# A change to a kernel

A Trainium2 kernel in raw Bass. Each change is traced through the code before it is run; then its result is given, and at the end why.

## The inputs

From the reference program:

~~~python
kernel_name = 'mk_decoder_postln_d1_seqx_r8_d5aff5'
~~~

The reference program's inputs, by name, type and shape:

~~~text
x: float32 [64, 64, 256]
ctx_2048: float32 [64, 64, 256]
mask_1xSxS2_ff0: float32 [1, 64, 64]
L0_attn_qkv: float32 [256, 768]
L0_attn_o_proj: float32 [256, 256]
L0_attn_gamma: float32 [256]
L0_attn_beta: float32 [256]
L0_xattn_Wq: float32 [256, 2048]
L0_xattn_bq: float32 [2048]
L0_xattn_Wk: float32 [256, 512]
L0_xattn_bk: float32 [512]
L0_xattn_Wv: float32 [256, 512]
L0_xattn_bv: float32 [512]
L0_xattn_Wo: float32 [2048, 256]
L0_xattn_qn_w: float32 [128]
L0_xattn_kn_w: float32 [128]
L0_ffn_gate_w: float32 [64, 256]
L0_ffn_gu_w: float32 [64, 128, 256]
L0_ffn_dp_w: float32 [64, 256, 64]
L0_ffn_sh_gate_w: float32 [64, 256]
L0_ffn_sh_up_w: float32 [64, 256]
L0_ffn_sh_down_w: float32 [256, 64]
L0_ffn_sh_gate1_w: float32 [1, 256]
~~~

## The kernel

This version passes the check below. Parts that the changes do not touch are left out, as marked.

~~~python
from collections import namedtuple
from contextlib import ExitStack
import concourse.bass as bass
from concourse import mybir
F32 = mybir.dt.float32
F32R = mybir.dt.float32r
BF16 = mybir.dt.bfloat16
I32 = mybir.dt.int32
U32 = mybir.dt.uint32
ALU = mybir.AluOpType
ACT = mybir.ActivationFunctionType
AX = mybir.AxisListType
P = 128
B, S, D = 64, 64, 256
C = D // P
N = B * S
TILES = N // P
HEADS, KV, HD = 16, 4, 128
PAIRS = HEADS // 2
# ... lines 20 to 27 stand in the diff
SLOT8, TOK, GATE = D, D + TOP_K, D + TOP_K + 1
REGION = 3072
MIDDLE = 15
# ... lines 31 to 39 left out
LN_EPS, RMS_EPS = 1e-5, 1e-6
# ... lines 41 to 43 left out
HI, LO = 0, 1
PASSES = ((HI, HI), (LO, HI), (HI, LO))
def decoder(nc, x, ctx, mask, qkv, o_proj, gamma, beta, wq, bq, wk, bk, wv, bv, wo, qn_w, kn_w, router, gate_up,
# ... lines 47 to 56 left out
    count = kept.enter_context(nc.sbuf_tensor("count", [P, EXPERTS], F32))
    jump = kept.enter_context(nc.sbuf_tensor("jump", [P, EXPERTS], F32))
    w8 = kept.enter_context(nc.sbuf_tensor("w8", [P, TILES, TOP_K], F32))
    attention = {name: nc.alloc_semaphore(name) for name in ATTENTION_SIGNALS}
    attention_phase(nc, attention, x, ctx, mask, qkv, o_proj, gamma, beta, wq, bq, wk, bk, wv, bv, wo, qn_w, kn_w,
# ... lines 62 to 72 left out
Tile = namedtuple("Tile", "n slot uses")
def wait_alone(eng, signal, count, held):
    eng.wait_ge(signal, count)
# ... lines 76 to 87 stand in the diff
qt_copied scored cross_masked cross_max cross_shifted cross_exp cross_sum cross_recip cross_probs cross_pt
cross_pt_copied cross_out ot_hi ot_lo cross_proj h2_done h2_stats h2_moments h2_var h2_rstd x2_normed x2_transposed
x2t_copied routed logits_copied top8 top_removed top_mask top_bias route_exp shared_exp route_kept route_sum
# ... lines 91 to 94 left out
""".split()
def attention_phase(nc, sig, x, ctx, mask, qkv, o_proj, gamma, beta, wq, bq, wk, bk, wv, bv, wo, qn_w, kn_w, router,
                    x1_d, slot_d, row_d, meta_d, count, jump):
# ... lines 98 to 104 stand in the diff
        o_w = sb("o_w", [P, C, D])
        router_w = sb("router_w", [P, C, EXPERTS + 1])
        stage_b = sb("stage_b", [P, HEADS * D])
# ... lines 108 to 113 left out
        identity = sb("identity", [P, P])
# ... lines 115 to 119 left out
        x_res = sb("x_res", [P, D])
# ... lines 121 to 123 left out
        x_rs = sb("x_rs", [P, 1])
        x_hat = sb("x_hat", [P, D])
        x_g = sb("x_g", [P, D])
# ... lines 127 to 143 stand in the diff
        h1_ve = sb("h1_ve", [P, 1])
        h1_rs = sb("h1_rs", [P, 1])
        x1 = sb("x1", [P, D])
        x1t = [sb(f"x1t{n}", [P, C, P], F32R) for n in (HI, LO)]
        ctx_in = sb("ctx_in", [P, C, P])
        x1_res = sb("x1_res", [P, D])
        ctxt = [sb(f"ctxt{n}", [P, C, P], F32R) for n in (HI, LO)]
# ... lines 151 to 158 left out
        q_work = sb("q_work", [P, 2 * QW])
        q2 = q_work[:, 0:QW].rearrange("p (h d) -> p h d", d=HD)
        q2s = q_work[:, QW:2 * QW].rearrange("p (h d) -> p h d", d=HD)
# ... lines 162 to 170 left out
        o2t = [sb(f"o2t{n}", [P, HEADS, P], F32R) for n in (HI, LO)]
# ... lines 172 to 178 left out
        x2t = sb("x2t", [P, C, P])
# ... lines 180 to 184 left out
        before = sb("before", [P, P], BF16)
# ... lines 186 to 203 left out
        bank_a, bank_b, bank_c, bank_d, bank_e = bank("bank_a", 2), bank("bank_b", 1), bank("bank_c", 2), \
            bank("bank_d", 2), bank("bank_e", 1)
        def split3(w):
            return w.rearrange("(c p) n -> p c n", p=P)
        def at(tile, stage, *which):
            if tile is not None:
                stage(tile.n, *which)
        def at_slot(tile, stage, *which):
            if tile is not None:
# ... lines 213 to 220 stand in the diff
        def pipeline(eng, step, until=TILES, ahead=None, middle=None):
            def peeled(i):
                step(*(Tile(i - k, (i - k) % 2, (i - k) // 2) if 0 <= i - k < TILES else None
# ... lines 224 to 228 left out
            def looped(low, high):
                with eng.Fori(low // 2, high // 2) as two:
# ... lines 231 to 242 left out
        def _(sp):
# ... lines 244 to 249 left out
            def load_x_residual(t):
                sp.wait_ge(sig["h1_done"], t)
                sp.dma_start(x_res[:, :], x[bass.ts(t, P), :]).then_inc(sig["x_res_loaded"], 16)
# ... lines 253 to 271 left out
            def more(t):
                return t is not None and not (isinstance(t, int) and t + 1 >= TILES)
# ... lines 274 to 284 left out
            for part, source in ((gamma_b, gamma), (beta_b, beta)):
                sp.dma_start(part[:, :], source.partition_broadcast(P)).then_inc(sig["norm_loaded"], 16)
            sp.dma_start(q_work[:, 0:C * 3 * D].rearrange("p (c n) -> p c n", c=C), split3(qkv))\
              .then_inc(sig["qkv_loaded"], 16)
            kv_stage = stage_b[:, 0:C * 2 * KW].rearrange("p (c n) -> p c n", c=C)
# ... lines 290 to 296 stand in the diff
                    k = min(8, n - first)
                    sp.dma_start(pages[:, first:first + k, :], zeros[:, :].unsqueeze(1).to_broadcast([P, k, XW]))\
                      .then_inc(sig["slots_cleared"], 16)
            def ahead(i):
                if i == 1:
                    sp.wait_ge(sig["wkv_lo"], 1)
                    sp.dma_start(stage_b[:, :].rearrange("p (h n) -> p h n", h=HEADS),
                                 wo.rearrange("(h p) n -> p h n", p=P)).then_inc(sig["wo_loaded"], 16)
# ... lines 305 to 314 left out
        def _(pool):
# ... lines 316 to 320 left out
            nc.gpsimd.memset(p1t[:, :], 1.0).then_inc(sig["order_made"], 1)
# ... lines 322 to 334 left out
            nc.gpsimd.affine_select(out=p1t[:, :], in_=p1t[:, :], compare_op=ALU.is_ge, fill=0.0,
                                    base=-1, pattern=[[1, P]], channel_multiplier=-1).then_inc(sig["order_made"], 1)
            pool.wait_ge(sig["order_made"], 2)
            nc.gpsimd.tensor_copy(before[:, :], p1t[:, :]).then_inc(sig["tables_made"], 1)
            nc.gpsimd.memset(identity[:, :], 0.0).then_inc(sig["identity_zeroed"], 1)
            nc.gpsimd.memset(causal[:, :], 0.0).then_inc(sig["causal_zeroed"], 1)
            pool.wait_ge(sig["identity_zeroed"], 1)
            nc.gpsimd.affine_select(out=identity[:, :], in_=identity[:, :], compare_op=ALU.not_equal, fill=1.0,
# ... lines 343 to 351 left out
            pool.wait_ge(sig["norm_loaded"], 32)
# ... lines 353 to 358 left out
            def power(done, out_, base, width, start, n1):
                pool.wait_ge(sig[start], n1)
# ... lines 361 to 367 left out
            def scale_x(t):
                pool.wait_ge(sig["x_hat"], t + 1)
                nc.gpsimd.tensor_tensor(x_g[:, :], x_hat[:, :], gamma_b[:, :], ALU.mult).then_inc(sig["x_scaled"], 1)
                pool.wait_ge(sig["x_scaled"], t + 1)
                nc.gpsimd.tensor_tensor(x_n[:, :], x_g[:, :], beta_b[:, :], ALU.add).then_inc(sig["x_normed"], 1)
# ... lines 373 to 377 left out
            def square_keys(t):
                pool.wait_ge(sig["k_biased"], t + 1)
                nc.gpsimd.tensor_tensor(k2s[:, :, :], k2[:, :, :], k2[:, :, :], ALU.mult).then_inc(sig["k_squared"], 1)
            def scale_queries(t):
                pool.wait_ge(sig["q_rstd"], 2 * t + 2)
                nc.gpsimd.tensor_tensor(q2s[:, half:, :], q2[:, half:, :],
                                        q2_rs[:, half:].unsqueeze(2).to_broadcast([P, half, HD]),
                                        ALU.mult).then_inc(sig["q_normed_b"], 1)
            def scale_keys(t):
                pool.wait_ge(sig["k_rstd"], t + 1)
                nc.gpsimd.tensor_tensor(k2s[:, :, :], k2[:, :, :], k2_rs[:, :].unsqueeze(2).to_broadcast([P, KV, HD]),
                                        ALU.mult).then_inc(sig["k_normed"], 1)
            def bias_values(t):
                if isinstance(t, int) and t == 0:
                    pool.wait_ge(sig["small_loaded"], 16 * SMALL)
                pool.wait_ge(sig["v2_copied"], t + 1)
                pool.wait_ge(sig["cross_out"], 2 * t)
                nc.gpsimd.tensor_tensor(flat(v2[:, :, :]), v2_new[:, :], bkv_b[:, KW:2 * KW], ALU.add)\
                    .then_inc(sig["v2_biased"], 1)
            def scatter(tile, k):
                t, slot, uses = tile
                if k == 0:
                    if isinstance(t, int) and t == 0:
# ... lines 401 to 428 left out
        def _(pe):
            def transpose_in(target, source):
                for c in range(C):
                    last = nc.tensor.transpose(target[:, c * P:(c + 1) * P], source[:, c * P:(c + 1) * P],
                                               identity[:, :])
                return last
            def product(target, left, right):
                for n, (a, b) in enumerate(PASSES):
                    for c in range(C):
                        last = nc.tensor.matmul(target, left[a][:, c, :], right(b, c), start=(n == 0 and c == 0),
                                                stop=(n == len(PASSES) - 1 and c == C - 1))
                return last
            def x_transpose(t):
                pe.wait_ge(sig["x_normed"], t + 1)
                pe.wait_ge(sig["qkt_copied"], t)
                transpose_in(bank_a[:, 0, :], x_n).then_inc(sig["xn_transposed"], 1)
            def self_project(t):
# ... lines 446 to 485 stand in the diff
            def query_project(t, g):
                if isinstance(t, int) and t == 0 and g == 0:
# ... lines 488 to 494 left out
                product(bank_c[:, g % 2, :], x1t, lambda b, c: wq_w[b][:, c, g * 512:(g + 1) * 512])\
                    .then_inc(sig["q_projected"], 1)
            def key_project(t):
                if isinstance(t, int) and t == 0:
# ... lines 499 to 501 left out
                product(bank_c[:, 0, :], ctxt, lambda b, c: wkv_w[b][:, c, 0:KW]).then_inc(sig["k_projected"], 1)
            def value_project(t):
                pe.wait_ge(sig["q_biased"], 4 * t + 4)
                product(bank_c[:, 1, :], ctxt, lambda b, c: wkv_w[b][:, c, KW:2 * KW]).then_inc(sig["v2_projected"], 1)
            def query_transpose(t, n):
# ... lines 507 to 512 left out
                for h in range(half):
                    last = nc.tensor.transpose(bank_c[:, h // 4, (h % 4) * P:(h % 4 + 1) * P], q2s[:, n * half + h, :],
                                               identity[:, :])
                last.then_inc(sig["q_transposed"], 1)
            def key_transpose(t):
                pe.wait_ge(sig["k_normed"], t + 1)
                if not (isinstance(t, int) and t < 2):
                    pe.wait_ge(sig["logits_copied"], t - 1)
                for g in range(KV):
                    last = nc.tensor.transpose(bank_e[:, 0, g * P:(g + 1) * P], k2s[:, g, :], identity[:, :])
                last.then_inc(sig["k_transposed"], 1)
            def cross_score(t):
                pe.wait_ge(sig["kt_copied"], t + 1)
                pe.wait_ge(sig["qt_copied"], 2 * t + 2)
                for n in range(2):
                    for p in range(PAIRS):
                        last = nc.tensor.matmul(bank_c[:, n, p * S:(p + 1) * S],
                                                q2t[:, n, 2 * p:2 * p + 2, :].rearrange("p h s -> p (h s)"),
                                                k2t[:, p // 2, n * S:(n + 1) * S], start=True, stop=True)
                    last.then_inc(sig["scored"], 1)
            def cross_probs_transpose(t):
                pe.wait_ge(sig["cross_probs"], t + 1)
                pe.wait_ge(sig["h2_done"], t)
                for p in range(PAIRS):
                    last = nc.tensor.transpose(bank_d[:, p // 4, (p % 4) * P:(p % 4 + 1) * P],
                                               s2[:, p, :, :].rearrange("p a b -> p (a b)"), identity[:, :])
                last.then_inc(sig["cross_pt"], 1)
            def cross_attend(t, m):
# ... lines 541 to 545 left out
                for g in range(2 * m, 2 * m + 2):
                    for n in range(2):
                        last = nc.tensor.matmul(bank_d[:, n, (g % 2) * 256:(g % 2 + 1) * 256],
                                                v2[n * S:(n + 1) * S, g, :], p2t[n * S:(n + 1) * S, 2 * g:2 * g + 2, :],
                                                start=True, stop=True)
                last.then_inc(sig["cross_out"], 1)
            def cross_output(t):
                if isinstance(t, int) and t == 0:
                    pe.wait_ge(sig["wo_lo"], 1)
                pe.wait_ge(sig["ot_lo"], 4 * t + 4)
                for n, (a, b) in enumerate(PASSES):
                    for h in range(HEADS):
                        last = nc.tensor.matmul(bank_d[:, 0, 0:D], o2t[a][:, h, :], wo_w[b][:, h, :],
                                                start=(n == 0 and h == 0),
                                                stop=(n == len(PASSES) - 1 and h == HEADS - 1))
                last.then_inc(sig["cross_proj"], 1)
# ... lines 562 to 566 left out
            def route_score(t):
                pe.wait_ge(sig["x2t_copied"], t + 1)
                for c in range(C):
                    last = nc.tensor.matmul(bank_e[:, 0, 0:EXPERTS + 1], x2t[:, c, :], router_w[:, c, :],
                                            start=(c == 0), stop=(c == C - 1))
                last.then_inc(sig["routed"], 1)
            def rank(t):
                if isinstance(t, int) and t == 0:
                    pe.wait_ge(sig["tables_made"], TABLES)
                pe.wait_ge(sig["top_mask"], t + 1)
                pe.wait_ge(sig["kt_copied"], min(t + 3, TILES) if isinstance(t, int) else t + 3)
# ... lines 578 to 580 left out
            def step(a, b, c, d, e, f):
                at(c, self_attend)
                at(d, query_transpose, 0)
# ... lines 584 to 590 stand in the diff
                at(b, self_score)
                at(f, rank)
# ... lines 593 to 600 left out
                at(c, query_project, 3)
                at(b, self_probs_transpose)
                at(d, cross_probs_transpose)
# ... lines 604 to 610 stand in the diff
            def copy(done, target, source, start, count):
                act.wait_ge(sig[start], count)
                nc.scalar.activation(target, source, ACT.Copy).then_inc(sig[done], 1)
            def self_exp(t):
                act.wait_ge(sig["self_bias"], t + 1)
                nc.scalar.activation(p1[:, :], s1[:, :], ACT.Exp, bias=s1_bias[:, :], scale=SELF_SCALE,
                                     accum_out=p1_sum[:, :]).then_inc(sig["self_exp"], 1)
                if isinstance(t, int) and t == 0:
                    copy("wq_hi", flat(wq_w[HI][:, :, :]), q_work[:, :], "wq_loaded", 16)
            def square_queries(t, g):
                act.wait_ge(sig["q_biased"], 4 * t + g + 1)
                nc.scalar.activation(q2s[:, 4 * g:4 * g + 4, :], q2[:, 4 * g:4 * g + 4, :], ACT.Square)\
# ... lines 623 to 640 stand in the diff
                act.wait_ge(sig["v2_projected"], t)
                copy("ctx_hi", flat(ctxt[HI][:, :, :]), flat(ctx_in[:, :, :]), "ctx_loaded", 16 * t + 16)
            def copy_values(t):
                act.wait_ge(sig["v2_biased"], t)
                copy("v2_copied", v2_new[:, :], bank_c[:, 1, :], "v2_projected", t + 1)
            def copy_cross_probs(t):
                copy("cross_pt_copied", flat(p2t[:, :, :]), flat(bank_d[:, :, :]), "cross_pt", t + 1)
            def copy_x2(t):
                act.wait_ge(sig["routed"], t)
                copy("x2t_copied", flat(x2t[:, :, :]), bank_e[:, 0, 0:D], "x2_transposed", t + 1)
            def copy_keys(t):
                if isinstance(t, int) and t == 0:
                    act.wait_ge(sig["key_scale"], 1)
                act.wait_ge(sig["k_transposed"], t + 1)
                nc.scalar.activation(flat(k2t[:, :, :]), bank_e[:, 0, :], ACT.Copy, scale=key_scale[:, :])\
                    .then_inc(sig["kt_copied"], 1)
            def copy_queries(t, n):
                copy("qt_copied", q2t[:, :, n * half:(n + 1) * half, :].rearrange("p b h s -> p h b s"),
                     flat(bank_c[:, :, :]).rearrange("p (h b s) -> p h b s", b=2, s=S), "q_transposed", 2 * t + n + 1)
# ... lines 660 to 663 left out
            def cross_out_high(t, m):
                for n in range(2):
                    copy("ot_hi", o2t[HI][:, m * half:(m + 1) * half, n * S:(n + 1) * S],
                         bank_d[:, n, :].rearrange("p (h s) -> p h s", s=S), "cross_out", 2 * t + m + 1)
            def route_exp(t):
                act.wait_ge(sig["top_bias"], t + 1)
                nc.scalar.activation(rexp[:, :], logits[:, 0:EXPERTS], ACT.Exp, bias=top_neg[:, :])\
                    .then_inc(sig["route_exp"], 1)
                nc.scalar.activation(sh_e[:, :], logits[:, EXPERTS:EXPERTS + 1], ACT.Exp, scale=-1.0)\
# ... lines 673 to 679 stand in the diff
                at(d, copy_queries, 1)
                at(e, cross_out_high, 1)
                at(c, x1_high)
# ... lines 683 to 690 left out
                at(b, copy_self_probs)
                at(d, copy_cross_probs)
                at(c, copy_values)
# ... lines 694 to 709 stand in the diff
            pipeline(act, step, ahead=ahead)
        @block.vector
        def _(dve):
# ... lines 713 to 724 stand in the diff
                    .then_inc(sig[done], 1)
            def x_moments(t):
                dve.wait_ge(sig["x_loaded"], 16 * t + 16)
                moments(x_in, x_stat, x_mv, x_ve, "x", t + 1)
# ... lines 729 to 735 stand in the diff
                if isinstance(t, int) and t == 1:
                    low("wo_lo", flat(wo_w[LO][:, :, :]), stage_b[:, :], flat(wo_w[HI][:, :, :]), "wo_hi", 1)
            def self_mask(t):
                dve.wait_ge(sig["self_scored"], t + 1)
                nc.vector.tensor_tensor(s1[:, :], bank_a[:, 1, 0:P], causal[:, :], ALU.add)\
                    .then_inc(sig["self_masked"], 1)
                dve.wait_ge(sig["self_masked"], t + 1)
                nc.vector.reduce_max(s1_max[:, :], s1[:, :], AX.X).then_inc(sig["self_max"], 1)
                dve.wait_ge(sig["self_max"], t + 1)
                nc.vector.tensor_scalar_mul(s1_bias[:, :], s1_max[:, :], -SELF_SCALE).then_inc(sig["self_bias"], 1)
# ... lines 746 to 762 stand in the diff
            def x1_low(t):
                low("x1_lo", flat(x1t[LO][:, :, :]), bank_b[:, 0, 0:D], flat(x1t[HI][:, :, :]), "x1_hi", t + 1)
            def ctx_low(t):
                low("ctx_lo", flat(ctxt[LO][:, :, :]), flat(ctx_in[:, :, :]), flat(ctxt[HI][:, :, :]), "ctx_hi", t + 1)
            def bias_keys(t):
                dve.wait_ge(sig["k_projected"], t + 1)
                nc.vector.tensor_tensor(flat(k2[:, :, :]), bank_c[:, 0, :], bkv_b[:, 0:KW], ALU.add)\
                    .then_inc(sig["k_biased"], 1)
            def mean_square(squares, ss, ve, name, n1):
                nc.vector.tensor_reduce(ss, squares, AX.X, ALU.add).then_inc(sig[name + "_sumsq"], 1)
                dve.wait_ge(sig[name + "_sumsq"], n1)
                nc.vector.tensor_scalar(ve, ss, 1.0 / HD, RMS_EPS, ALU.mult, ALU.add)\
                    .then_inc(sig[name + "_var"], 1)
# ... lines 776 to 778 left out
            def query_bias(t, g):
                dve.wait_ge(sig["q_projected"], 4 * t + g + 1)
                nc.vector.tensor_tensor(q_work[:, g * 512:(g + 1) * 512], bank_c[:, g % 2, :],
                                        bq_b[:, g * 512:(g + 1) * 512], ALU.add).then_inc(sig["q_biased"], 1)
# ... lines 783 to 786 left out
            def query_norm(t):
                dve.wait_ge(sig["q_rstd"], 2 * t + 1)
                nc.vector.tensor_tensor(q2s[:, 0:half, :], q2[:, 0:half, :],
                                        q2_rs[:, 0:half].unsqueeze(2).to_broadcast([P, half, HD]), ALU.mult)\
                    .then_inc(sig["q_normed_a"], 1)
            def cross_mask(t, n):
                dve.wait_ge(sig["scored"], 2 * t + n + 1)
                nc.vector.tensor_tensor(s2[:, :, n, :], bank_c[:, n, :].rearrange("p (a e) -> p a e", e=S),
                                        mask_t[:, :].unsqueeze(1).to_broadcast([P, PAIRS, S]), ALU.add)\
# ... lines 796 to 804 left out
            def cross_sum(t):
                dve.wait_ge(sig["cross_exp"], t + 1)
                nc.vector.tensor_reduce(s2_sum[:, :], rows, AX.X, ALU.add).then_inc(sig["cross_sum"], 1)
                dve.wait_ge(sig["cross_sum"], t + 1)
                nc.vector.reciprocal(s2_rec[:, :], s2_sum[:, :]).then_inc(sig["cross_recip"], 1)
            def cross_normalise(t):
                dve.wait_ge(sig["cross_recip"], t + 1)
                nc.vector.tensor_tensor(rows, rows, s2_rec[:, :].unsqueeze(2).to_broadcast([P, HEADS, S]),
                                        ALU.mult).then_inc(sig["cross_probs"], 1)
# ... lines 814 to 818 left out
            def x2_add(t):
                dve.wait_ge(sig["cross_proj"], t + 1)
                dve.wait_ge(sig["x1_res_loaded"], 16 * t + 16)
                nc.vector.tensor_tensor(h2[:, :], x1_res[:, :], bank_d[:, 0, 0:D], ALU.add).then_inc(sig["h2_done"], 1)
# ... lines 823 to 834 left out
            def route_choose(t):
                n1 = t + 1
                dve.wait_ge(sig["routed"], n1)
                nc.vector.tensor_copy(logits[:, :], bank_e[:, 0, 0:EXPERTS + 1]).then_inc(sig["logits_copied"], 1)
                wait_alone(dve, sig["logits_copied"], n1, sig["dve_held"])
                nc.vector.max(top[:, :], logits[:, 0:EXPERTS]).then_inc(sig["top8"], 1)
                dve.wait_ge(sig["top8"], n1)
# ... lines 842 to 844 left out
                dve.wait_ge(sig["top_removed"], n1)
                nc.vector.tensor_tensor(chosen[:, :], rest[:, :], logits[:, 0:EXPERTS], ALU.not_equal)\
                    .then_inc(sig["top_mask"], 1)
            def route_weigh(tile):
                t, slot, uses = tile
                n1 = t + 1
                dve.wait_ge(sig["top_mask"], n1)
                dve.wait_ge(sig["route_exp"], n1)
                nc.vector.tensor_tensor(rkept[:, :], rexp[:, :], chosen[:, :], ALU.mult).then_inc(sig["route_kept"], 1)
                dve.wait_ge(sig["shared_exp"], n1)
                nc.vector.tensor_scalar_add(sh_p[:, :], sh_e[:, :], 1.0).then_inc(sig["shared_plus"], 1)
                dve.wait_ge(sig["route_kept"], n1)
                nc.vector.tensor_reduce(rsum[:, :], rkept[:, :], AX.X, ALU.add).then_inc(sig["route_sum"], 1)
                dve.wait_ge(sig["shared_plus"], n1)
                nc.vector.reciprocal(xrow[slot][:, GATE:GATE + 1], sh_p[:, :]).then_inc(sig["shared_gate"], 1)
                dve.wait_ge(sig["route_sum"], n1)
                nc.vector.reciprocal(rrec[:, :], rsum[:, :]).then_inc(sig["route_recip"], 1)
                dve.wait_ge(sig["route_recip"], n1)
# ... lines 863 to 865 left out
            def mid_way():
# ... lines 867 to 879 left out
                for k in range(6):
                    dve.wait_ge(sig["mid_step"], 5 + k)
                    old, new, d = scan[k % 2], scan[1 - k % 2], 1 << k
                    nc.vector.tensor_tensor(new[:, EXPERTS:], old[:, EXPERTS:], old[:, EXPERTS - d:2 * EXPERTS - d],
                                            ALU.add).then_inc(sig["mid_step"], 1)
# ... lines 885 to 893 left out
            def place(tile):
                t, slot, uses = tile
                n1 = t + 1
# ... lines 897 to 900 left out
                dve.wait_ge(sig["ranked"], n1)
# ... lines 902 to 905 left out
                dve.wait_ge(sig["placed"], n1)
                if half_way:
# ... lines 908 to 910 left out
                    nc.vector.tensor_tensor(extra[:, :], beyond[:, :], jump[:, :], ALU.mult)                        .then_inc(sig["beyond_moved"], 1)
                    dve.wait_ge(sig["beyond_moved"], n2)
                    nc.vector.tensor_tensor(ranks[:, :], ranks[:, :], extra[:, :], ALU.add).then_inc(sig["moved"], 1)
# ... lines 914 to 916 left out
                wait_alone(dve, sig["slots_kept"], n1, sig["dve_held"])
# ... lines 918 to 951 left out
            def ahead(i):
                if i == 0:
                    dve.wait_ge(sig["causal_made"], 1)
                elif i == 2:
                    dve.wait_ge(sig["small_loaded"], 16 * SMALL)
# ... lines 957 to 972 left out
def expert_phase(nc, sig, gate_up, down, slot_d, row_d, meta_d, y_d, place_d, first_d, bound_d, count, jump, w8):
    with ExitStack() as stack:
        def sb(name, shape, dt=F32):
            return stack.enter_context(nc.sbuf_tensor(name, shape, dt))
        gu = sb("gu", [P, EPAIRS * 512 + 256])
        dp = sb("dp", [INNER, 2, EPAIRS, D])
        identity = sb("identity3", [P, P])
# ... lines 980 to 996 left out
        earlier = sb("earlier", [P, 3])
# ... lines 998 to 1027 left out
        target = [sb(f"target{n}", [P, 2], U32) for n in range(8)]
# ... lines 1029 to 1112 left out
        def _(pool):
            nc.gpsimd.memset(identity[:, :], 0.0).then_inc(sig["identity_zeroed3"], 1)
# ... lines 1115 to 1141 left out
        def _(pe):
# ... lines 1143 to 1160 left out
            def gate_and_up(s):
                if s == 0:
                    pe.wait_ge(sig["shared_in"], 48)
                if s == SHARED_STEPS:
                    pe.wait_ge(sig["weights_in"], 48 * (GROUPS - 1))
# ... lines 1166 to 1207 left out
        def _(act):
            def copy_x(s):
# ... lines 1210 to 1212 left out
                nc.scalar.activation(xt[s % 2][:, :, :, :].rearrange("p j c n -> p (j c n)"), bank_x[:, s % 2, :],
                                     ACT.Copy).then_inc(sig["x_copied"], 1)
# ... lines 1215 to 1235 left out
        def _(dve):
# ... lines 1237 to 1252 left out
            def table_scan(k):
# ... lines 1254 to 1256 left out
                nc.vector.tensor_tensor(new[:, EXPERTS:], old[:, EXPERTS:], old[:, EXPERTS - d:2 * EXPERTS - d],
                                        ALU.add).then_inc(sig["counted_up"], 1)
# ... lines 1259 to 1261 left out
            def table_find(c):
# ... lines 1263 to 1268 left out
                nc.vector.tensor_scalar(junk[:, 1, 0:EXPERTS // 2], scan[0][:, EXPERTS + 1::2], i, None, ALU.is_le,
                                        ALU.add, accum_out=pair[:, c:c + 1]).then_inc(sig["found"], 1)
# ... lines 1271 to 1286 left out
            def table_rows():
# ... lines 1288 to 1292 left out
                nc.vector.scalar_tensor_tensor(place[:, :, 0], pair[:, :], 512.0 - 2 * INNER, scaled[:, 0, :],
                                               ALU.mult, ALU.add).then_inc(sig["depth"], 1)
                nc.vector.scalar_tensor_tensor(place[:, :, 1], pair[:, :], float(D - 2 * EPAIRS * D), scaled[:, 1, :],
                                               ALU.mult, ALU.add).then_inc(sig["depth"], 1)
# ... lines 1297 to 1299 left out
                nc.vector.tensor_tensor(moved[:, :], far[:, :], jumped[:, :], ALU.mult).then_inc(sig["depth"], 1)
                nc.vector.tensor_tensor(skipped[:, :], far[:, :], depth[:, :], ALU.mult).then_inc(sig["depth"], 1)
            def table_starts():
                dve.wait_ge(sig["depth"], 13)
                nc.vector.scalar_tensor_tensor(back[:, :], depth[:, :], float(REGION // P), short[:, :], ALU.is_lt,
                                               ALU.mult).then_inc(sig["depth"], 1)
                nc.vector.scalar_tensor_tensor(bounds[:, 1, :], skipped[:, :], -float(P), held[:, :], ALU.mult, ALU.add)\
                    .then_inc(sig["depth"], 1)
                nc.vector.tensor_tensor(base_row[:, :], start[:, :], moved[:, :], ALU.add).then_inc(sig["depth"], 1)
# ... lines 1309 to 1316 left out
                nc.vector.tensor_tensor(rowi[:, :], first[:, :], base_row[:, :], ALU.add).then_inc(sig["depth"], 1)
                nc.vector.tensor_tensor(bounds[:, 0, :], first[:, :], base_row[:, :], ALU.add).then_inc(sig["depth"], 1)
# ... lines 1319 to 1359 left out
            def gate_inner(s):
# ... lines 1361 to 1363 left out
                nc.vector.tensor_tensor(inter[s % 2][:, :, :], silu[s % 2][:, :, :],
                                        bank_g[:, s % 2, 0:2 * P].rearrange("p (j x) -> p j x", j=2)[:, :, INNER:],
                                        ALU.mult).then_inc(sig["gated"], 1)
            def copy_y(s):
# ... lines 1368 to 1374 left out
                for j in range(2):
                    last = nc.vector.scalar_tensor_tensor(y[s % 4][:, j, :], bank_y[:, s % 2, j * D:(j + 1) * D],
                                                          x_in[s % 8][:, j, GATE:GATE + 1], x_in[s % 8][:, j, 0:D],
                                                          ALU.mult, ALU.add)
                last.then_inc(sig["y_copied"], 1)
            def find_weights(n):
# ... lines 1381 to 1394 left out
                else:
                    dve.wait_ge(sig["w_kept"], t + 1)
                    nc.vector.tensor_reduce(w8[:, t, :], w_match[:, :, :], AX.X, ALU.add).then_inc(sig["w_summed"], 1)
# ... lines 1398 to 1426 left out
def combine_phase(nc, sig, y_d, w8, out):
    with ExitStack() as stack:
        def sb(name, shape, dt=F32):
            return stack.enter_context(nc.sbuf_tensor(name, shape, dt))
        LOADS = 3
        AHEAD = 2
        BY_DVE = TOP_K - AHEAD
# ... lines 1434 to 1438 left out
        stat = sb("stat", [P, 2, 6])
        mv = sb("mv", [P, 4, 2])
        ve = sb("ve", [P, 4])
# ... lines 1442 to 1477 left out
        def _(act):
            def weigh(t):
# ... lines 1480 to 1482 left out
                for n in range(AHEAD):
                    nc.scalar.activation(weighed[t % 4][:, n, :], rows[t % LOADS][:, BY_DVE + n, :], ACT.Copy,
                                         scale=w8[:, t, BY_DVE + n:BY_DVE + n + 1]).then_inc(sig["weighed"], 1)
# ... lines 1486 to 1496 left out
        def _(dve):
            def add(t, k):
# ... lines 1499 to 1508 left out
            def stats(t):
                dve.wait_ge(sig["summed"], BY_DVE * (t + 1))
                nc.vector.bn_stats(stat[:, t % 2, :], total[t % 4][:, :]).then_inc(sig["stats"], 1)
            def moments(t):
                dve.wait_ge(sig["stats"], t + 1)
                nc.vector.bn_aggr(mv[:, t % 4, :], stat[:, t % 2, :]).then_inc(sig["moments"], 1)
            def spread(t):
                dve.wait_ge(sig["moments"], t + 1)
                nc.vector.tensor_scalar_add(ve[:, t % 4:t % 4 + 1], mv[:, t % 4, 1:2], LN_EPS).then_inc(sig["var"], 1)
            def norm(t):
# ... lines 1519 to 1521 left out
                nc.vector.tensor_scalar(result[t % 4][:, :], total[t % 4][:, :], mv[:, t % 4, 0:1],
                                        rs[:, t % 4:t % 4 + 1], ALU.subtract, ALU.mult).then_inc(sig["normed"], 1)
# ... lines 1524 to 1571 left out
~~~

## The check

Each version is built for the chip and then run in the instruction-level simulator with its race detector on. The run must end, and the outputs must be finite and agree with the reference within bounds. A version can fail by a data race, a semaphore race, a deadlock, NaN or inf, wrong values, a read of memory that it has not written, or a refusal by the build. The simulator fills memory that was never written with NaN and refuses most reads of bytes that still belong to an earlier tile.

## Change 1, to the kernel above

~~~diff
--- before.py
+++ after.py
@@ -20,8 +20,6 @@
 QW, KW = HEADS * HD, KV * HD
 EXPERTS, INNER, TOP_K = 64, 64, 8
 EPAIRS = EXPERTS // 2 + 1
-GROUP = 3
-GROUPS = EPAIRS // GROUP
 GROUP = 3
 GROUPS = EPAIRS // GROUP
 XW = 272
@@ -76,12 +74,12 @@
     eng.sem_inc(held)
 ATTENTION_SIGNALS = """
 dve_held sp_held
-norm_loaded qkv_loaded wkv_loaded wq_loaded wo_loaded small_loaded
+norm_loaded qkv_loaded o_loaded fused_turned fused_copied fused_made wkv_loaded wq_loaded wo_loaded small_loaded
 qkv_hi qkv_lo wkv_hi wkv_lo wq_hi wq_lo wo_hi wo_lo
 key_scale_a key_scale constants identity_zeroed identity_made causal_zeroed causal_half causal_made
 x_loaded x_res_loaded x1_res_loaded x1_stored x_stats x_moments x_var x_rstd x_hat x_scaled x_normed xn_transposed
-xn_hi xn_lo qk_projected v_projected qk_copied v_copied qk_transposed qkt_copied self_scored self_masked self_max
-self_bias self_exp self_recip self_probs self_pt self_pt_copied self_out self_ot self_proj h1_done h1_stats h1_moments h1_var
+xn_hi xn_full xn_lo qk_projected qk_copied qk_transposed qkt_copied self_scored self_masked self_max
+self_bias self_exp self_recip self_pt self_pt_copied self_proj h1_done h1_stats h1_moments h1_var
 h1_rstd x1_normed x1_transposed x1_hi x1_lo
 ctx_loaded ctx_hi ctx_lo k_projected v2_projected k_biased v2_copied v2_biased k_squared k_sumsq k_var k_rstd
 k_normed k_transposed kt_copied q_projected q_biased q_squared q_sumsq q_var q_rstd q_normed_a q_normed_b q_transposed
@@ -98,7 +96,7 @@
     with ExitStack() as stack:
         def sb(name, shape, dt=F32):
             return stack.enter_context(nc.sbuf_tensor(name, shape, dt))
-        qkv_w = [sb(f"qkv_w{n}", [P, C, 3 * D], F32R) for n in (HI, LO)]
+        qkv_w = [sb(f"qkv_w{n}", [P, C, 2 * D], F32R) for n in (HI, LO)]
         wq_w = [sb(f"wq_w{n}", [P, C, QW], F32R) for n in (HI, LO)]
         wkv_w = [sb(f"wkv_w{n}", [P, C, 2 * KW], F32R) for n in (HI, LO)]
         wo_w = [sb(f"wo_w{n}", [P, HEADS, D], F32R) for n in (HI, LO)]
@@ -127,17 +125,16 @@
         x_n = sb("x_n", [P, D])
         xnt = [sb(f"xnt{n}", [P, C, P], F32R) for n in (HI, LO)]
         qk = sb("qk", [P, 2 * D])
-        v = sb("v", [P, D])
-        qkt = sb("qkt", [P, 2 * C, P])
+        v = qk[:, D:2 * D]
+        tt = sb("tt", [P, C, P])
+        xnf = sb("xn_full", [P, C, P])
         s1 = sb("s1", [P, P])
         s1_max = sb("s1_max", [P, 1])
         s1_bias = sb("s1_bias", [P, 1])
         p1 = sb("p1", [P, P])
         p1_sum = sb("p1_sum", [P, 1])
         p1_rec = sb("p1_rec", [P, 1])
-        p1n = sb("p1n", [P, P])
         p1t = sb("p1t", [P, P])
-        o1t = sb("o1t", [P, C, P])
         h1 = sb("h1", [P, D])
         h1_stat = sb("h1_stat", [P, 6])
         h1_mv = sb("h1_mv", [P, 2])
@@ -213,8 +210,10 @@
                 stage(tile, *which)
         def flat(a):
             return a.rearrange("p a b -> p (a b)")
+        qkv_stage = q_work[:, 0:C * 3 * D].rearrange("p (c n) -> p c n", c=C)
+        turned = [q_work[:, (3 + n) * 2 * D:(4 + n) * 2 * D].rearrange("p (k n) -> p k n", k=C) for n in range(3)]
         half = HEADS // 2
-        SMALL = 9
+        SMALL = 8
         LAG = 5
         FIRST = LAG + 1
         TABLES = 7
@@ -290,7 +289,7 @@
             sp.dma_start(kv_stage[:, :, 0:KW], split3(wk)).then_inc(sig["wkv_loaded"], 16)
             sp.dma_start(kv_stage[:, :, KW:2 * KW], split3(wv)).then_inc(sig["wkv_loaded"], 16)
             sp.dma_start(ctx_in[:, :, :], ctx[:, :, 0:P]).then_inc(sig["ctx_loaded"], 16)
-            sp.wait_ge(sig["qkv_lo"], 1)
+            sp.wait_ge(sig["fused_made"], 1)
             sp.dma_start(q_work[:, :].rearrange("p (c n) -> p c n", c=C), split3(wq)).then_inc(sig["wq_loaded"], 16)
             def clear(pages, n):
                 for first in range(0, n, 8):
@@ -446,40 +445,26 @@
                 if isinstance(t, int) and t == 0:
                     pe.wait_ge(sig["qkv_lo"], 1)
                 pe.wait_ge(sig["xn_lo"], t + 1)
-                product(bank_a[:, 1, :], xnt, lambda b, c: qkv_w[b][:, c, 0:2 * D]).then_inc(sig["qk_projected"], 1)
-                product(bank_a[:, 0, 0:D], xnt, lambda b, c: qkv_w[b][:, c, 2 * D:3 * D])\
-                    .then_inc(sig["v_projected"], 1)
+                product(bank_a[:, 1, :], xnt, lambda b, c: qkv_w[b][:, c, :]).then_inc(sig["qk_projected"], 1)
             def self_transpose(t):
                 pe.wait_ge(sig["qk_copied"], t + 1)
-                pe.wait_ge(sig["v_copied"], t + 1)
-                for c in range(2 * C):
+                for c in range(C):
                     last = nc.tensor.transpose(bank_a[:, 0, c * P:(c + 1) * P], qk[:, c * P:(c + 1) * P],
                                                identity[:, :])
                 last.then_inc(sig["qk_transposed"], 1)
             def self_score(t):
                 pe.wait_ge(sig["qkt_copied"], t + 1)
                 for c in range(C):
-                    last = nc.tensor.matmul(bank_a[:, 1, 0:P], qkt[:, c, :], qkt[:, C + c, :], start=(c == 0),
+                    last = nc.tensor.matmul(bank_a[:, 1, 0:P], tt[:, c, :], xnf[:, c, :], start=(c == 0),
                                             stop=(c == C - 1))
                 last.then_inc(sig["self_scored"], 1)
             def self_probs_transpose(t):
-                pe.wait_ge(sig["self_probs"], t + 1)
+                pe.wait_ge(sig["self_exp"], t + 1)
                 pe.wait_ge(sig["x1_lo"], t)
-                nc.tensor.transpose(bank_b[:, 0, 0:P], p1n[:, :], identity[:, :]).then_inc(sig["self_pt"], 1)
+                nc.tensor.transpose(bank_b[:, 0, 0:P], p1[:, :], identity[:, :]).then_inc(sig["self_pt"], 1)
             def self_attend(t):
                 pe.wait_ge(sig["self_pt_copied"], t + 1)
-                for c in range(C):
-                    last = nc.tensor.matmul(bank_b[:, 0, c * P:(c + 1) * P], v[:, c * P:(c + 1) * P], p1t[:, :],
-                                            start=True, stop=True)
-                last.then_inc(sig["self_out"], 1)
-            def self_output(t):
-                if isinstance(t, int) and t == 0:
-                    pe.wait_ge(sig["small_loaded"], 16 * SMALL)
-                pe.wait_ge(sig["self_ot"], t + 1)
-                for c in range(C):
-                    last = nc.tensor.matmul(bank_b[:, 0, 0:D], o1t[:, c, :], o_w[:, c, :], start=(c == 0),
-                                            stop=(c == C - 1))
-                last.then_inc(sig["self_proj"], 1)
+                nc.tensor.matmul(bank_b[:, 0, 0:D], p1t[:, :], v, start=True, stop=True).then_inc(sig["self_proj"], 1)
             def x1_transpose(t):
                 pe.wait_ge(sig["x1_normed"], t + 1)
                 transpose_in(bank_b[:, 0, :], x1).then_inc(sig["x1_transposed"], 1)
@@ -584,7 +569,6 @@
                 at_slot(f, x2_transpose)
                 at(b, self_project)
                 at(f, route_score)
-                at(c, self_output)
                 at(b, self_transpose)
                 at(d, key_transpose)
                 at(d, query_transpose, 1)
@@ -604,7 +588,26 @@
                 at(c, key_project)
                 at(c, value_project)
                 at(d, cross_attend, 0)
+            def fuse():
+                pe.wait_ge(sig["qkv_loaded"], 16)
+                for n, target in enumerate((bank_c[:, 0, :], bank_c[:, 1, :], bank_d[:, 0, :])):
+                    for k in range(C):
+                        for c in range(C):
+                            last = nc.tensor.transpose(target[:, k * D + c * P:k * D + (c + 1) * P],
+                                                       qkv_stage[:, c, n * D + k * P:n * D + (k + 1) * P], identity[:, :])
+                    last.then_inc(sig["fused_turned"], 1)
+                pe.wait_ge(sig["fused_copied"], 3)
+                pe.wait_ge(sig["o_loaded"], 16)
+                for c in range(C):
+                    for k in range(C):
+                        nc.tensor.matmul(bank_d[:, c, 0:D], turned[0][:, k, c * P:(c + 1) * P], turned[1][:, k, :],
+                                         start=(k == 0), stop=(k == C - 1))
+                    for k in range(C):
+                        last = nc.tensor.matmul(bank_d[:, c, D:2 * D], turned[2][:, k, c * P:(c + 1) * P], o_w[:, k, :],
+                                                start=(k == 0), stop=(k == C - 1))
+                last.then_inc(sig["fused_made"], 1)
             pe.wait_ge(sig["identity_made"], 1)
+            fuse()
             pipeline(pe, step)
         @block.scalar
         def _(act):
@@ -623,18 +626,15 @@
                     .then_inc(sig["q_squared"], 1)
             def x_high(t):
                 copy("xn_hi", flat(xnt[HI][:, :, :]), bank_a[:, 0, 0:D], "xn_transposed", t + 1)
+                copy("xn_full", flat(xnf[:, :, :]), bank_a[:, 0, 0:D], "xn_transposed", t + 1)
                 if isinstance(t, int) and t == 1:
                     copy("wo_hi", flat(wo_w[HI][:, :, :]), stage_b[:, :], "wo_loaded", 16)
             def copy_qk(t):
                 copy("qk_copied", qk[:, :], bank_a[:, 1, :], "qk_projected", t + 1)
-            def copy_v(t):
-                copy("v_copied", v[:, :], bank_a[:, 0, 0:D], "v_projected", t + 1)
             def copy_qkt(t):
-                copy("qkt_copied", flat(qkt[:, :, :]), bank_a[:, 0, :], "qk_transposed", t + 1)
+                copy("qkt_copied", flat(tt[:, :, :]), bank_a[:, 0, 0:D], "qk_transposed", t + 1)
             def copy_self_probs(t):
                 copy("self_pt_copied", p1t[:, :], bank_b[:, 0, 0:P], "self_pt", t + 1)
-            def copy_self_out(t):
-                copy("self_ot", flat(o1t[:, :, :]), bank_b[:, 0, 0:D], "self_out", t + 1)
             def x1_high(t):
                 copy("x1_hi", flat(x1t[HI][:, :, :]), bank_b[:, 0, 0:D], "x1_transposed", t + 1)
             def ctx_high(t):
@@ -673,7 +673,6 @@
                     .then_inc(sig["shared_exp"], 1)
             def step(a, b, c, d, e, f):
                 at(b, copy_qk)
-                at(b, copy_v)
                 at(f, route_exp)
                 at(b, copy_qkt)
                 at(d, copy_keys)
@@ -694,16 +693,19 @@
                 at(d, cross_out_high, 0)
                 at(e, copy_x2)
                 at(c, copy_queries, 0)
-                at(b, copy_self_out)
-            copy("qkv_hi", flat(qkv_w[HI][:, :, :]), q_work[:, 0:C * 3 * D], "qkv_loaded", 16)
+            act.dma_start(o_w[:, :, :], split3(o_proj)).then_inc(sig["o_loaded"], 16)
             for part, source in ((bq_b[:, :], bq), (bkv_b[:, 0:KW], bk), (bkv_b[:, KW:2 * KW], bv)):
                 act.dma_start(part, source.partition_broadcast(P)).then_inc(sig["small_loaded"], 16)
             for n in range(2):
                 act.dma_start(mask_t[n * S:(n + 1) * S, :], mask).then_inc(sig["small_loaded"], 16)
             act.dma_start(qn_c[:, :], qn_w.rearrange("(p a) -> p a", a=1)).then_inc(sig["small_loaded"], 16)
             act.dma_start(kn_c[:, :], kn_w.rearrange("(p a) -> p a", a=1)).then_inc(sig["small_loaded"], 16)
-            act.dma_start(o_w[:, :, :], split3(o_proj)).then_inc(sig["small_loaded"], 16)
             act.dma_start(router_w[:, :, :], split3(router)).then_inc(sig["small_loaded"], 16)
+            for n, source in enumerate((bank_c[:, 0, :], bank_c[:, 1, :], bank_d[:, 0, :])):
+                act.wait_ge(sig["fused_turned"], n + 1)
+                nc.scalar.activation(flat(turned[n]), source, ACT.Copy, scale=0.5 if n == 2 else 1.0)\
+                    .then_inc(sig["fused_copied"], 1)
+            copy("qkv_hi", flat(qkv_w[HI][:, :, :]), flat(bank_d[:, :, :]), "fused_made", 1)
             def ahead(i):
                 if i == 0:
                     copy("wkv_hi", flat(wkv_w[HI][:, :, :]), stage_b[:, 0:C * 2 * KW], "wkv_loaded", 32)
@@ -713,12 +715,12 @@
             def low(done, target, source, high, ready, count):
                 dve.wait_ge(sig[ready], count)
                 nc.vector.tensor_tensor(target, source, high.bitcast(F32), ALU.subtract).then_inc(sig[done], 1)
-            def moments(source, stat, mv, ve, name, n1):
+            def moments(source, stat, mv, ve, name, n1, eps=LN_EPS):
                 nc.vector.bn_stats(stat[:, :], source[:, :]).then_inc(sig[name + "_stats"], 1)
                 wait_alone(dve, sig[name + "_stats"], n1, sig["dve_held"])
                 nc.vector.bn_aggr(mv[:, :], stat[:, :]).then_inc(sig[name + "_moments"], 1)
                 dve.wait_ge(sig[name + "_moments"], n1)
-                nc.vector.tensor_scalar_add(ve[:, :], mv[:, 1:2], LN_EPS).then_inc(sig[name + "_var"], 1)
+                nc.vector.tensor_scalar_add(ve[:, :], mv[:, 1:2], eps).then_inc(sig[name + "_var"], 1)
             def normalise(done, target, source, mv, rs, name, n1):
                 dve.wait_ge(sig[name + "_rstd"], n1)
                 nc.vector.tensor_scalar(target, source[:, :], mv[:, 0:1], rs[:, :], ALU.subtract, ALU.mult)\
@@ -729,7 +731,7 @@
             def x_norm(t):
                 normalise("x_hat", x_hat[:, :], x_in, x_mv, x_rs, "x", t + 1)
                 if isinstance(t, int) and t == 0:
-                    low("qkv_lo", flat(qkv_w[LO][:, :, :]), q_work[:, 0:C * 3 * D], flat(qkv_w[HI][:, :, :]),
+                    low("qkv_lo", flat(qkv_w[LO][:, :, :]), flat(bank_d[:, :, :]), flat(qkv_w[HI][:, :, :]),
                         "qkv_hi", 1)
             def x_low(t):
                 low("xn_lo", flat(xnt[LO][:, :, :]), bank_a[:, 0, 0:D], flat(xnt[HI][:, :, :]), "xn_hi", t + 1)
@@ -746,17 +748,16 @@
             def self_normalise(t):
                 dve.wait_ge(sig["self_exp"], t + 1)
                 nc.vector.reciprocal(p1_rec[:, :], p1_sum[:, :]).then_inc(sig["self_recip"], 1)
-                dve.wait_ge(sig["self_recip"], t + 1)
-                nc.vector.tensor_scalar_mul(p1n[:, :], p1[:, :], p1_rec[:, :]).then_inc(sig["self_probs"], 1)
                 if isinstance(t, int) and t == 0:
                     low("wq_lo", flat(wq_w[LO][:, :, :]), q_work[:, :], flat(wq_w[HI][:, :, :]), "wq_hi", 1)
             def x1_add(t):
                 dve.wait_ge(sig["self_proj"], t + 1)
                 dve.wait_ge(sig["x_res_loaded"], 16 * t + 16)
-                nc.vector.scalar_tensor_tensor(h1[:, :], x_res[:, :], 2.0, bank_b[:, 0, 0:D], ALU.mult, ALU.add)\
+                dve.wait_ge(sig["self_recip"], t + 1)
+                nc.vector.scalar_tensor_tensor(h1[:, :], bank_b[:, 0, 0:D], p1_rec[:, :], x_res[:, :], ALU.mult, ALU.add)\
                     .then_inc(sig["h1_done"], 1)
                 dve.wait_ge(sig["h1_done"], t + 1)
-                moments(h1, h1_stat, h1_mv, h1_ve, "h1", t + 1)
+                moments(h1, h1_stat, h1_mv, h1_ve, "h1", t + 1, LN_EPS / 4)
             def x1_norm(t):
                 dve.wait_ge(sig["x1_stored"], 16 * t)
                 normalise("x1_normed", x1[:, :], h1, h1_mv, h1_rs, "h1", t + 1)
~~~

### Trace

1. Hunks in order.
- Constants: a duplicate GROUP/GROUPS pair goes.
- Signals: o_loaded, fused_turned, fused_copied, fused_made and xn_full come; v_projected, v_copied, self_probs, self_out and self_ot go.
- qkv_w shrinks to [P,2,512].
- v becomes qk[:,256:512]; tt and xnf [P,2,128] are new; qkt, p1n and o1t go.
- qkv_stage is q_work[0:1536]; turned[n] is q_work[1536+512n:2048+512n]; SMALL goes from 9 to 8.
- SP: the wq load into q_work waits on fused_made.
- PE: one product into bank_a[1]; C transposes; the score reads tt and xnf; p1 is transposed directly; self_attend is one matmul; self_output goes.
- PE step drops self_output.
- PE fuse() runs before the pipeline and uses bank_c and bank_d.
- ACT x_high gains a copy bank_a[0] to xnf; copy_v and copy_self_out go.
- ACT step drops copy_v.
- ACT prologue: step drops copy_self_out; o_w loads on o_loaded; three turned copies; qkv_hi reads bank_d.
- DVE: moments takes eps; qkv_lo reads bank_d; normalisation moves into x1_add, with eps/4.

2. turned[n][p,k,d] = W_n[d, k*128+p], times 0.5 for n = 2. The first matmul pair gives bank_d[:,c,0:D] = rows c*128.. of Wq Wk^T; the second gives 0.5 Wv Wo. So qk holds T = xn Wq Wk^T and v = 0.5 xn Wv Wo. The score tt^T xnf = T xn^T = Q K^T. self_attend gives p1 v, unnormalised, and h1 = (p1 v)*p1_rec + x_res, which is half of the old 2x + attention. Halving h1 quarters the variance, and `LN_EPS / 4` matches. Values agree.

3. Groups in bank_d[:,c]. The group on columns 0:256 ends before the second `start=(k == 0)` on 256:512. The Trainium skill, "PSUM — Partial Sum Buffer", states that a first matmul clears bits and leaves data, so the finished first half survives. Each output is 256 fp32 columns inside one bank.

4. fuse() ordering. PE waits for identity_made and qkv_loaded 16, then writes bank_c[0], bank_c[1] and bank_d[0]. fused_turned reaches 1, 2, 3 on the last transpose of each bank. ACT copy n waits for n+1 and reads a bank that PE has finished. PE rewrites bank_d[0] only after `fused_copied` 3. turned spans 1536:3072 of 4096 columns, clear of qkv_stage. Every operand is F32, and turned is written before it is read.

5. q_work reuse. The wq DMA overwrites all of q_work after fused_made 1. That increment sits on the last matmul, and matmuls complete in program order, so every read of turned has ended. The ACT writes into turned ended before fused_copied 3. This is closed by `sp.wait_ge(sig["fused_made"], 1)`.

6. bank_d readers. qkv_hi (ACT) waits for fused_made; qkv_lo (DVE) waits for qkv_hi 1, so the two never overlap. PE's next write to bank_d comes after self_project(0), which waits for qkv_lo 1. bank_c's next write follows fused_copied 3 in the same way.

7. small_loaded count: 3 biases + 2 mask halves + qn + kn + router = 8 DMAs, 128 = 16*SMALL. The removed self_output carried PE's only printed wait on small_loaded. route_score reads router_w later; it is reached through x2t_copied, downstream of DVE, whose `ahead` waits on small_loaded at i == 2. The order holds through that chain.

8. The new copy in x_high. Both ACT copies read bank_a[:,0,0:D] and wait only for xn_transposed t+1. The first increments xn_hi, the second xn_full. On DVE, `low("xn_lo", flat(xnt[LO]...), bank_a[:, 0, 0:D], ..., "xn_hi", t + 1)` waits only for xn_hi. For t = 0: PE raises xn_transposed to 1, ACT copies into xnt[HI] and raises xn_hi to 1, and ACT's next instruction, the xn_full copy, already has its wait met and starts. The same increment releases DVE's subtract, which reads the same bank and all four quadrants. Does anything separate the two? The printed x_low has no wait on xn_full, and the diff adds no wait on xn_full anywhere; the name is new, so unchanged lines cannot wait on it. The same happens for t = 15 (xn_hi 16) and t = 31 (xn_hi 32). The Trainium skill, "PSUM — Partial Sum Buffer", states that a ScalarE read and a VectorE read of one bank and quadrant together raise a collision, reads against reads included. Before the change ACT had finished with the bank when xn_hi fired. Now the two reads are unordered on every tile: a PSUM bank conflict.

9. The same copy against PE. self_transpose(t) rewrites bank_a[0] after `qk_copied` t+1. copy_qk(t) follows x_high(t) on ACT, since it needs qk_projected t+1, which needs xn_lo and so xn_hi. That order rests on ACT's FIFO queue, not on an xn_full wait. self_score(t) reads xnf after qkt_copied t+1, likewise a later ACT instruction. The dropped v_copied wait guarded a bank_a[0] use that no longer exists.

10. xnf overwrite. x_high(t+1) writes xnf after xn_transposed t+2. x_transpose(t+1) waits on `qkt_copied` t+1, the same count that self_score(t) waits on. Whether x_transpose stands after self_score in PE's step is in lines left out.

11. v inside qk. self_attend(t) reads qk[:,256:512] as the first item of the step, before self_project(t+1) in the same step. copy_qk(t+1) writes qk after qk_projected t+2, which completes after that matmul. Closed by PE order.

12. p1, p1_sum, p1_rec. self_exp(t+1) writes p1 after self_bias t+2, behind self_score(t+1), which PE issues after self_probs_transpose(t) of the previous step. p1_sum is read by the reciprocal of tile t; the place of self_normalise in DVE's step is left out. x1_add waits for self_recip t+1 before using p1_rec. The instruction has one PSUM tensor, an SBUF pointer scalar and one SBUF tensor, which is legal.

13. bank_b[0]. self_attend waits for self_pt_copied t+1 before it overwrites; x1_add reads after self_proj; x1_transpose waits for x1_normed, which follows h1_done. The removed self_out and self_ot waits guarded only the removed o1t path.

14. Weighing. Shapes, counts and arithmetic hold, and the prologue is ordered. The fault in step 8 arises at tile 0 and on each later tile, with no semaphore between ACT's xn_full copy and DVE's xn_lo subtract on bank_a[0]. The missing xn_full waits in steps 9 and 10 come later and are only possible faults. The forecast is a failure by a PSUM bank conflict, reported as a data race at the first x_low.

Verdict before the run: it fails with a data race (chance of passing: 17 in 100).

### Result

The version failed with a data race.

~~~text
PsumBankConflict: PSUM bank conflict (core 0): DVE READ(bank_a) and the earlier Activation READ(bank_a) both use PSUM bank 0, partitions 0-31, and nothing orders them: the earlier instruction is Activation instruction #16 and engine DVE is only synchronized with Activation instructions through #15.
Prior Instruction I-2635 : ACT Activation wait:S[xn_transposed]>=1 out=[dt.float32@xn_full_set:[[256, 128], [1, 256]]] in=[dt.float32@bank_a_set:[[1024, 128], [1, 256]], 0, 1, 0] func=ActivationFunctionType.Copy  update:S[xn_full]++1
Current Instruction I-3137 : DVE TensorTensor wait:S[xn_hi]>=1 out=[dt.float32r@xnt1_set:[[256, 128], [1, 256]]] in=[dt.float32@bank_a_set:[[1024, 128], [1, 256]], dt.float32@xnt0_set:[[256, 128], [1, 256]]] op=AluOpType.subtract  update:S[xn_lo]++1
~~~

## Trying a fix

Step 8 found it: Activation instruction #16 is the tile-0 `xn_full` copy, I-2635; the DVE subtract I-3137 waits only for `xn_hi` 1, hence synchronization through #15. A repair can make `x_low` await `xn_full` too. Waiting there retains both copies and the `xn_hi` dependency.

~~~diff
--- before.py
+++ after.py
@@ -735,4 +735,5 @@
                         "qkv_hi", 1)
             def x_low(t):
+                dve.wait_ge(sig["xn_full"], t + 1)
                 low("xn_lo", flat(xnt[LO][:, :, :]), bank_a[:, 0, 0:D], flat(xnt[HI][:, :, :]), "xn_hi", t + 1)
                 if isinstance(t, int) and t == 1:
~~~

Each tile raises `xn_full` once, so count `t + 1` orders the second ACT read before DVE reads bank_a. Both copies need only `xn_transposed`, so the added wait closes no cycle. Later PE rewrites still follow `xn_lo`. The main risk is a fault hidden behind this one: `p1_rec` must outlive its tile until `x1_add`, and the DVE step order is left out. The bank conflict itself should be gone, and passing is likely. Chance of passing: 80 in 100.

The patched version passed the check.

The run confirms that making DVE wait for the second ACT read cures the conflict; the patched version was not run on a chip. Both copies and the change's fused weights stay. The patch gives up only the overlap of the two reads of `bank_a`, which was the fault. Swapping the two copies in `x_high` would likely also serve (not run). The `p1_rec` order that the forecast feared raised no fault here.

## Why change 1 failed

The Trainium skill, "PSUM — Partial Sum Buffer", states that ScalarE and VectorE may not access one bank and quadrant at once, even when both read; it reports error status 1004 and mostly wrong data for colliding readers, to which a run on a chip would be open when the reads overlap (not run). Before the change, the `xn_hi` copy was the only read of `bank_a` in `x_high`, so waiting on `xn_hi` covered it.

The trace in hindsight. Step 8 decided it. Step 14 is wrong in one phrase: it counts step 10 as a missing `xn_full` wait, while step 10 concerns `x_high(t+1)` overwriting `xnf` before `self_score(t)` has read it, which a wait on `xn_full` would not order. Step 7 rested on left-out lines for the chain from DVE's `ahead` to `x2t_copied`; steps 10 and 12 named their gaps. In the failing version the orders of step 9 rested on ACT's in-order queue and held there, so step 14 is also wrong to call step 9 a possible fault. In the patched version they also hold by semaphores: DVE waits on `xn_full` before it raises `xn_lo`, and PE's `self_project` waits on `xn_lo`. The order left open in step 10 is unchanged, and the checker did not raise it. The pass also bears out, in the simulator, the arithmetic of step 2, the accumulation of step 3 and the ordering of steps 4 to 7.

To carry over. When a change adds an access to a PSUM bank after the instruction whose increment releases another engine's access to that bank and quadrant, check whether something, directly or through a chain, orders the other engine's access against the new one too; ScalarE and VectorE collide on one bank and quadrant even when both only read.
